# A change to a kernel

A Trainium2 kernel in raw Bass. Each change is traced through the code before it is run; then its result is given, and at the end why.

## The inputs

From the reference program:

~~~python
kernel_name = 'mk_gps_d1_gnn_r8_1a441d'
~~~

The reference program's inputs, by name, type and shape:

~~~text
x: float32 [6250, 256]
src: int32 [100000]
dst: int32 [100000]
L0_gnn_weight: float32 [256, 256]
L0_gnn_attn_l: float32 [4, 64]
L0_gnn_attn_r: float32 [4, 64]
L0_mix_w_qkv: float32 [1536, 256]
L0_mix_w_out: float32 [256, 512]
L0_mix_b_out: float32 [256]
L0_ffn_router_w1: float32 [256, 128]
L0_ffn_router_b1: float32 [128]
L0_ffn_router_w2: float32 [128, 6]
L0_ffn_router_b2: float32 [6]
L0_ffn_expert_w1: float32 [6, 256, 256]
L0_ffn_expert_b1: float32 [6, 256]
L0_ffn_expert_w2: float32 [6, 256, 256]
L0_ffn_expert_b2: float32 [6, 256]
L0_ffn_expert_w3: float32 [6, 256, 256]
L0_ffn_expert_b3: float32 [6, 256]
~~~

## The kernel

This version passes the check below. Parts that the changes do not touch are left out, as marked.

~~~python
import concourse.bass as bass
from concourse import mybir
from contextlib import ExitStack
FP32 = mybir.dt.float32
FP32R = mybir.dt.float32r
I32 = mybir.dt.int32
ALU = mybir.AluOpType
ACT = mybir.ActivationFunctionType
AX = mybir.AxisListType
N, D = 6250, 256
GH, GC = 4, 64
MH, MC = 8, 64
MI = MH * MC
E, F, RH = 6, 256, 128
EPS = 1e-5
P = 125
T = N // P
KC = D // 128
CH = 5
CHUNKS = T // CH
XB, XS = 5, 3
PR = T // 2
KB, VB, LAG = 4, 3, 3
XTW = D + GH
GW = D + 2 * GH
SQ = MC + 1
Q = 10
SIZES = (4, 5, 4, 4, 3, 3, 2)
ENDS = tuple(sum(SIZES[:g + 1]) for g in range(len(SIZES)))
GROUPS = len(SIZES)
RB = 4
SLOTS = 5
S = 128
HB = 2
REG = N + S
EP = 8
NT = (N + E * (S - 1)) // S
PAIRS = NT // HB
U = 14
U1 = 10
EL, SETS = 1, 4
ROW = D + 6
C_NMR, C_R, C_W, C_TOK, C_POS = D, D + 1, D + 2, D + 4, D + 5
ALL = 2 * PAIRS
AHEAD = 8
YB = 7
CB = 6
SKIP = 1 << 20
LW = KC * F
EW = 3 * LW
ROUNDS = 3 * E
AL_STEPS, R_STEPS = 6, 21
ROUTE_STEPS = (0, 1, 9, 15)
ROUTE = {end - 1: g for g, end in enumerate(ENDS)}
STATS_AT = {c: max(0, -(-(CH * c - 7) // 2)) for c in range(2, CHUNKS)}
PREP_EPS, PREP_BO, PREP_W = 1, 15, 20
POOL_C = 17
def group_of(i):
    return next(g for g in range(GROUPS) if i < ENDS[g])
def tiles_of(g):
    return range(2 * (ENDS[g] - SIZES[g]), 2 * ENDS[g])
def gps_layer(nc, x, src, dst, w_kv, w_q, w_oT, b_out, w_g, a_l, a_r, rw1, rb1, rw2, rb2,
              ew1, eb1, ew2, eb2, ew3, eb3, out):
    ctx = ExitStack()
    with ctx:
        def sb(name, shape, dt=FP32):
            return ctx.enter_context(nc.sbuf_tensor(name, shape, dt))
        def sem(name):
            return ctx.enter_context(nc.semaphore(name))
        def placed(name, shape, dt=FP32):
            at = -(-nc.sbuf_base // 32) * 32
            return sb(name, shape, dt), at
        def over(name, shape, at, dt=FP32):
            return nc.alloc_sbuf_tensor_at(name, shape, dt, offset=at)[:, :]
        xt_tab = nc.dram_tensor("xt_tab", (N, GW), FP32, kind="Internal").ap()
        tab0 = nc.dram_tensor("tab0", (E * REG + S, ROW), FP32, kind="Internal").ap()
        tab1 = nc.dram_tensor("tab1", (E * REG + S, ROW), FP32, kind="Internal").ap()
        wt_h = nc.dram_tensor("wt_h", (E, 128, EW), FP32, kind="Internal").ap()
        wt_l = nc.dram_tensor("wt_l", (E, 128, EW), FP32, kind="Internal").ap()
# ... lines 80 to 86 left out
        (wkv_h, wkv_h_at), (wkv_l, wkv_l_at) = [placed(f"wkv_{q}", [128, KC, 2 * MI], FP32R) for q in "hl"]
        (wg_h, wg_h_at), (wg_l, wg_l_at) = [placed(f"wg_{q}", [128, KC, GW], FP32R) for q in "hl"]
        (x_h, x_h_at), (x_l, x_l_at) = [placed(f"x_{q}", [128, T, KC, 128], FP32R) for q in "hl"]
        rw1_sb = sb("rw1_sb", [128, KC, RH])
# ... lines 91 to 102 left out
        staged = sb("staged", [128, 6 * D])
        mix_h, mix_l = wg_h[:, :, 0:D], wg_l[:, :, 0:D]
        xc = [rows[0:P, at:at + CH * D].rearrange("p (g n) -> p g n", g=CH)
              for rows, at in ((xring, 0), (xring, CH * D), (gsum_sb, 0), (gsum_sb, CH * D), (work, 3 * MI))]
# ... lines 107 to 161 left out
        NTT = NT
# ... lines 163 to 181 left out
        WT = HB * KC * S
        xe = staged[:, 0:2 * HB * D].rearrange("p (a b n) -> p a b n", a=2, b=HB)
        def halves(rows, at):
            return rows[:, at:at + WT].rearrange("p (b c n) -> p b c n", b=HB, c=KC)
        def rows_of(rows, at):
            return rows[:, at:at + HB * F].rearrange("p (b n) -> p b n", b=HB)
# ... lines 188 to 196 left out
        kv_ps = [ctx.enter_context(nc.psum_tensor(f"kv_ps{b}", [128, 2 * MI], FP32)) for b in range(2)]
        pt = [ctx.enter_context(nc.psum_tensor(f"pt{b}", [128, 512], FP32)) for b in range(2)]
        xt_ps = ctx.enter_context(nc.psum_tensor("xt_ps", [128, 512], FP32))
        d_ps = ctx.enter_context(nc.psum_tensor("d_ps", [128, 512], FP32))
        def quad(bank):
            return bank[:, 0:WT].rearrange("p (b c n) -> p b c n", b=HB, c=KC)
        def two_rows(bank):
            return bank[:, 0:HB * F].rearrange("p (b n) -> p b n", b=HB)
        banks = [kv_ps[b][:, 512 * h:512 * h + 512] for b in range(2) for h in range(2)]
        k_ps, v_ps = [banks[0], banks[2], pt[0][:, :], xt_ps[:, :]], [banks[1], banks[3], pt[1][:, :]]
        ma_ps = [two_rows(banks[b]) for b in range(2)]
        rh_ps = banks[2]
        lg_ps = [bank[0:P, 0:Q * EP].rearrange("p (g e) -> p g e", g=Q) for bank in (xt_ps, banks[3])]
        rk_ps = d_ps[0:P, 0:2 * EP].rearrange("p (k e) -> p k e", k=2)
        a_ps = [kv_ps[0][:, 2 * D * b:2 * D * (b + 1)].rearrange("p (b n) -> p b n", b=2) for b in range(2)]
        m_ps = [kv_ps[1][:, 512 * c:512 * c + D] for c in range(KC)]
        tin_ps, th1_ps, th2_ps = quad(pt[0]), quad(pt[1]), quad(xt_ps)
        l1_ps, l2_ps = two_rows(banks[0]), two_rows(banks[1])
        l3_ps = [two_rows(banks[2 + b]) for b in range(2)]
# ... lines 216 to 239 left out
        step_done, lgx_ready, ex2_done, d_ready, ex3_done = (sem("step_done"), sem("lgx_ready"), sem("ex2_done"),
                                                        sem("d_ready"), sem("ex3_done"))
        oh_ready, rk_done, row_ready = sem("oh_ready"), sem("rk_done"), sem("row_ready")
# ... lines 243 to 258 left out
        STORE = 16 * 2
        WIDE = (slice(0, 112), slice(112, P))
        def loaded(c):
            return x_in[c % XB], 64 * (c // XB + 1) - (32 if c % XB == 0 else 0)
        def cv_tile(r):
            return 2 + 5 * r // 2
        def scattered(g):
            return 16 * sum(2 * SIZES[a] for a in range(g % RB, g + 1, RB))
        def stored(g):
            return 32 * sum(SIZES[a] for a in range(g % RB, g + 1, RB))
        def experts(engine, regs, n):
            k, j = n // PAIRS, n % PAIRS
            part = regs[(n // EL) % SETS]
            if j == 0:
                engine.wait_ge(e_done, k + 1)
            engine.load(part, tab_e[0:1, k, j * HB:(j + EL) * HB])
            return [engine.snap(reg, min_val=0, max_val=E - 1) for reg in part]
        def expert_regs(engine, name):
            return [[engine.alloc_register(f"{name}{h}_{i}") for i in range(EL * HB)] for h in range(SETS)]
        def tiles(engine, regs, step):
            es = {}
            for n in range(-1, ALL + 2):
                if has(n) and n % EL == 0:
                    for i, e in enumerate(experts(engine, regs, n)):
                        es[n + i // HB, i % HB] = e
                step(n, es)
        def turn(n):
            return n // U
        def has(n):
            return 0 <= n < ALL
        def added(n):
            return z_out[n % YB], 16 * HB * (n // YB + 1)
        def copied(n):
            return second_out[n % CB], 16 * HB * (n // CB + 1)
# ... lines 293 to 295 left out
            def chunks(w):
                return w.rearrange("(c p) n -> p c n", p=128)
            def wide(to, frm, signal):
                for part in WIDE:
                    sp.dma_start(to[part], frm[part]).then_inc(signal, 16)
            def put(r):
                e, at = r // 3, (r % 3) * LW
                for tab, half in ((wt_h, cv_h[r % 2].bitcast(FP32)), (wt_l, cv_l[r % 2])):
                    sp.dma_start(tab[e, :, at:at + LW], half).then_inc(cv_out[r % 2], 16)
            def take(r):
                sp.dma_start(cv_raw[r % 2].rearrange("p (c n) -> p c n", c=KC),
                             (ew1, ew2, ew3)[r % 3][r // 3].rearrange("(c p) n -> p c n", p=128)).then_inc(raw_in[r % 2], 16)
            def load_x(c):
                for part in (slice(0, 3), slice(3, CH)):
                    wide(xc[c % XB][:, part, :], x_t[:, c * CH + part.start:c * CH + part.stop, :], x_in[c % XB])
# ... lines 311 to 346 left out
            def load_x2(i):
                wide(x2in[:, i % SLOTS, :, :], x_t[:, 2 * i:2 * i + 2, :], x2_in[i % SLOTS])
# ... lines 349 to 377 left out
            def fill_up(k):
                tab = (tab0, tab1)[k]
                sp.load(end_regs, fill[0:1, k, 0:E])
                for reg in end_regs:
                    end = sp.snap(reg, min_val=0, max_val=(E - 1) * REG + N)
                    sp.dma_start(tab[bass.ds(end, S), :], skip_rows[:, :]).then_inc(fill_out[k], 16)
# ... lines 384 to 409 left out
        def _(pool):
# ... lines 411 to 416 left out
            def normal(t):
                c = t // CH
                if t % CH == 0:
                    pool.wait_ge(fin_done, 2 * c + 2)
                if t >= 4:
                    pool.wait_ge(pt_ready, t - 3)
                at = c % 2 * CH + t % CH
                pool.tensor_scalar(xn[:, t % 4, :], xc[c % XB][:, t % CH, :], rs[:, at:at + 1], nmr[:, at:at + 1],
                                   ALU.mult, ALU.add).then_inc(xn_ready, 1)
            def kv_lower(part):
                half, c = part // 2, part % 2
                cols = slice(half * MI, half * MI + MI)
                pool.wait_ge(kv_hd, half + 1)
                pool.tensor_tensor(wkv_l[:, c, cols], kv_raw[:, c, cols], wkv_h[:, c, cols].bitcast(FP32),
                                   ALU.subtract).then_inc(kv_ld, 1)
            def kv_centre(part):
                half, c = part // 2, part % 2
                cols = slice(half * MI, half * MI + MI)
                kv_v = kv_raw[:, c, cols].rearrange("p (h n) -> p h n", n=MC)
                pool.wait_ge(mean_done, part + 1)
                pool.tensor_tensor(kv_v, kv_v, kv_mean[:, c, half * MH:half * MH + MH].unsqueeze(2).to_broadcast([128, MH, MC]),
                                   ALU.add).then_inc(kv_c, 1)
# ... lines 439 to 464 left out
            pool.iota(ebase[:, :, :], pattern=[[0, 2], [REG, EP]], base=0, channel_multiplier=0,
                      allow_small_or_imprecise_dtypes=True).then_inc(pool_c, 1)
            pool.memset(oh[:, :, :, :], 0.0).then_inc(pool_c, 1)
            pool.memset(carry[:, :, 1:Q], 1.0).then_inc(pool_c, 1)
            pool.memset(carry[:, :, 0:1], 0.0).then_inc(pool_c, 1)
            pool.iota(desc[:, :], pattern=[[-1, EP]], base=EP, channel_multiplier=0,
                      allow_small_or_imprecise_dtypes=True).then_inc(pool_c, 1)
            pool.iota(tok_all[:, :], pattern=[[1, T]], base=0, channel_multiplier=T).then_inc(pool_c, 1)
            pool.iota(jjs[:, :], pattern=[[S, NTT]], base=0, channel_multiplier=0,
                      allow_small_or_imprecise_dtypes=True).then_inc(pool_c, 1)
            pool.iota(jj[:, :], pattern=[[1, NTT]], base=0, channel_multiplier=0,
                      allow_small_or_imprecise_dtypes=True).then_inc(pool_c, 1)
            pool.memset(skip_rows[:, 0:C_TOK], 0.0).then_inc(pool_c, 1)
            pool.iota(skip_rows[:, C_TOK:ROW].bitcast(I32), pattern=[[0, 2]], base=SKIP,
# ... lines 479 to 484 left out
            def second_rows(n):
                u = n % U
                pool.wait_ge(r_in[u], 16 * HB * (turn(n) + 1))
                if n >= CB:
                    pool.wait_ge(*copied(n - CB))
                for h in range(HB):
                    pool.indirect_dma_start(
                        out=tab1, out_offset=bass.IndirectOffsetOnAxis(
                            ap=rb[u][:, h, C_POS:C_POS + 1].bitcast(I32), axis=0),
                        in_=rb[u][:, h, :], in_offset=None, bounds_check=E * REG - 1, oob_is_err=False
                    ).then_inc(second_out[n % CB], 16)
            def add_rows(n):
                u = n % U
                for h in range(HB):
                    pool.wait_ge(y_done, n * HB + h + 1)
                    pool.indirect_dma_start(
                        out=out, out_offset=bass.IndirectOffsetOnAxis(
                            ap=rb[u][:, h, C_TOK:C_TOK + 1].bitcast(I32), axis=0),
                        in_=yw[n % YB][:, h, :], in_offset=None, bounds_check=N - 1, oob_is_err=False, compute_op=ALU.add
                    ).then_inc(z_out[n % YB], 16)
# ... lines 505 to 516 left out
        def _(act):
            def stdev(c):
                part = slice(c % 2 * CH, c % 2 * CH + CH)
                act.wait_ge(ag_done, (c + 1) * CH)
                act.activation(sd[:, part], mv[:, part, 1], ACT.Sqrt, bias=eps_sb[0:P, 0:1]).then_inc(sd_done, 1)
            def upper(i):
                act.wait_ge(pt_ready, 2 * i + 2)
                act.activation(x_h[:, 2 * i:2 * i + 2, :, 0:P], quad(pt[i % 2])[:, :, :, 0:P], ACT.Copy).then_inc(xh_ready, 1)
            def table(t):
                act.wait_ge(xt_ready, t + 1)
                c = t // CH
                if t % CH == 0 and c >= XS:
                    act.wait_ge(xt_out[c % XS], STORE * (c // XS))
                act.activation(xts[c % XS][:, t % CH, :], banks[t % 4][0:P, 0:GW], ACT.Copy).then_inc(xts_done, 1)
# ... lines 531 to 533 left out
            act.wait_ge(wg_c, 1)
            act.activation(wg_h[:, :, :], wg_raw, ACT.Copy).then_inc(wg_hd, 1)
            upper(0)
            stdev(1)
# ... lines 538 to 550 left out
            def square(t, half):
                act.wait_ge((k_ready, v_ready)[half], t + 1)
                ins = act.activation(sq[t % 2][:, half * MH:(half + 1) * MH, 0:MC],
                                     (k_ps[t % KB], v_ps[t % VB])[half][0:P, :].rearrange("p (h n) -> p h n", n=MC), ACT.Square)
                return ins
            def exps():
                act.activation(al[:, 2, :, :], al[:, 1, :, :], ACT.Exp).then_inc(ex_done, 1)
# ... lines 558 to 586 left out
            for c in range(KC):
                act.wait_ge(m_done, c + 1)
                act.activation(mix_h[:, c, :], m_ps[c], ACT.Copy).then_inc(mh_done, 1)
            def relu(i):
                act.wait_ge(rh_done, i + 1)
                act.activation(rhT[:, :], rh_ps[:, 0:2 * P], ACT.Relu, bias=rb1_sb[:, 0:1]).then_inc(rhT_done, 1)
            def stdev2(i):
                part = slice(i % 2 * 2, i % 2 * 2 + 2)
                act.wait_ge(ag2_done, 2 * i + 2)
                act.activation(sd[:, part], mv[:, part, 1], ACT.Sqrt, bias=eps_sb[0:P, 0:1]).then_inc(sd2_done, 1)
            def normal2(i):
                g, q = group_of(i), i % 2
                act.wait_ge(fin2_done, 2 * i + 2)
                if i >= 2:
                    act.wait_ge(t2_done, i - 1)
                for h in range(2):
                    row = xr[g % RB][:, 2 * i + h - tiles_of(g)[0], :]
                    act.activation(xnr[:, q, h, :], row[:, 0:D], ACT.Identity, bias=row[:, C_NMR:C_NMR + 1],
                                   scale=row[:, C_R:C_R + 1]).then_inc(xn2_done, 1)
            def evict2(i):
                act.wait_ge(t2_done, i + 1)
                act.activation(xTr[:, :, :, 0:P], quad(pt[i % 2])[:, :, :, 0:P], ACT.Copy).then_inc(xT2_done, 1)
            def step(i):
                if i < PR:
# ... lines 611 to 615 left out
                if 0 <= i - 1 < PR:
                    evict2(i - 1)
                if i - 2 in ROUTE:
                    b = ROUTE[i - 2]
                    n = 2 * SIZES[b]
                    act.wait_ge(lgx_ready, b + 1)
                    act.activation(lg[:, 2, 0:n, :], lg[:, 1, 0:n, :], ACT.Exp).then_inc(ex2_done, 1)
                if i - 3 in ROUTE:
                    b = ROUTE[i - 3]
                    n = 2 * SIZES[b]
                    act.wait_ge(d_ready, b + 1)
# ... lines 627 to 631 left out
            def normal(n):
                act.wait_ge(r_in[n % U], 16 * HB * (turn(n) + 1))
                for h in range(HB):
                    row = rb[n % U][:, h, :]
                    act.activation(xe[:, n % 2, h, :], row[:, 0:D], ACT.Identity,
                                   bias=row[:, C_NMR:C_NMR + 1], scale=row[:, C_R:C_R + 1]).then_inc(xe_done, 1)
            def third_bias(n, es):
                if n >= YB:
                    act.wait_ge(*added(n - YB))
                for h in range(HB):
                    w = C_W + n // PAIRS
                    act.activation(yw[n % YB][:, h, :], b3_sb[:, bass.ds(es[n, h] * D, D)], ACT.Copy,
                                   scale=rb[n % U][:, h, w:w + 1]).then_inc(b3w_ready, 1)
# ... lines 645 to 661 left out
        def _(dve):
            done = [0]
            def link(ins):
                done[0] += 1
                ins.then_inc(prep, 1)
                dve.wait_ge(prep, done[0])
            def bc(ap, n):
                return ap.unsqueeze(len(ap.shape)).to_broadcast([*ap.shape, n])
# ... lines 670 to 682 left out
            def finish(c):
                part = slice(c % 2 * CH, c % 2 * CH + CH)
                dve.wait_ge(sd_done, c + 1)
                if c >= 2:
                    dve.wait_ge(xn_ready, (c - 1) * CH)
                dve.reciprocal(rs[:, part], sd[:, part]).then_inc(fin_done, 1)
                dve.wait_ge(fin_done, 2 * c + 1)
                dve.scalar_tensor_tensor(nmr[:, part], mv[:, part, 0], -1.0, rs[:, part], ALU.mult, ALU.mult).then_inc(fin_done, 1)
            def lower(i):
                dve.wait_ge(xh_ready, i + 1)
                dve.tensor_tensor(x_l[:, 2 * i:2 * i + 2, :, 0:P], quad(pt[i % 2])[:, :, :, 0:P],
                                  x_h[:, 2 * i:2 * i + 2, :, 0:P].bitcast(FP32), ALU.subtract).then_inc(xl_ready, 1)
            link(dve.memset(eps_sb[:, :], EPS))
# ... lines 696 to 707 left out
            dve.wait_ge(wg_hd, 1)
            dve.tensor_tensor(wg_l[:, :, :], wg_raw, wg_h[:, :, :].bitcast(FP32), ALU.subtract).then_inc(wg_ld, 1)
            dve.wait_ge(pool_c, 4)
            lower(0)
            stats(range(CH, 2 * CH))
            finish(1)
            def centre(part):
                half, c = part // 2, part % 2
                if part == 0:
                    dve.wait_ge(kv_in, 16)
                kv_v = kv_raw[:, c, half * MI:half * MI + MI].rearrange("p (h n) -> p h n", n=MC)
                mean_v = kv_mean[:, c, half * MH:half * MH + MH]
                link(dve.reduce_sum(mean_v, kv_v, axis=AX.X))
                dve.tensor_scalar(mean_v, mean_v, -1.0 / MC, None, ALU.mult).then_inc(mean_done, 1)
# ... lines 722 to 750 left out
                def al_link(ins):
                    n[0] += 1
                    ins.then_inc(al_step, 1)
                    dve.wait_ge(al_step, m * AL_STEPS + n[0])
# ... lines 755 to 765 left out
            def graph(m, part):
                b, at = m % 2, slice(m * CH, (m + 1) * CH)
                if part == 0:
                    dve.tensor_tensor(gp, xtg[:, b, :, 0:D].rearrange("p g (h n) -> p g h n", n=GC),
                                      bc(al[:, 3, :, :], GC), ALU.mult).then_inc(gp_done, 1)
                elif part == 1:
                    dve.wait_ge(gp_done, m + 1)
                    dve.tensor_tensor(g2, gp[:, :, 0:2, :], gp[:, :, 2:4, :], ALU.add).then_inc(g2_done, 1)
                else:
                    dve.wait_ge(g2_done, m + 1)
                    dve.tensor_tensor(gsum[:, at, :], g2[:, :, 0, :], g2[:, :, 1, :], ALU.add).then_inc(gs_done, 1)
            def piece(m, q):
                if q < 2:
                    weights(m, q)
                else:
                    graph(m, q - 2)
            def lower_cv(r):
                dve.wait_ge(cvh_done, r + 1)
                dve.tensor_tensor(cv_l[r % 2], cv_raw[r % 2], cv_h[r % 2].bitcast(FP32), ALU.subtract).then_inc(cvl_done, 1)
# ... lines 785 to 808 left out
            dve.wait_ge(dots_done, T)
            d_v = d_ps[:, :].rearrange("p (b n) -> p b n", b=MI // 128)
            for q in range(2):
                dve.tensor_copy(dotsT[MC * q:MC * (q + 1), :, MC * q:MC * (q + 1)],
# ... lines 813 to 819 left out
            def graph_rows(i):
                dve.wait_ge(x2_in[i % SLOTS], 32 * (i // SLOTS + 1))
                if i == 0:
                    dve.wait_ge(gs_done, CHUNKS)
                    dve.wait_ge(v_ready, T)
                if i >= 2:
                    dve.wait_ge(x2_done, i - 1)
                for h in range(2):
                    last = dve.tensor_tensor(y2[i % 2][:, h, :].rearrange("p (h n) -> p h n", n=GC),
                                             x2in[:, i % SLOTS, h, :].rearrange("p (h n) -> p h n", n=GC),
                                             gsum[:, 2 * i + h, :].unsqueeze(1).to_broadcast([P, GH, GC]), ALU.add)
                last.then_inc(y2_done, 1)
            graph_rows(0)
            for c in range(KC):
                dve.wait_ge(mh_done, c + 1)
                dve.tensor_tensor(mix_l[:, c, :], m_ps[c], mix_h[:, c, :].bitcast(FP32), ALU.subtract).then_inc(ml_done, 1)
            dve.wait_ge(pool_c, POOL_C)
            link(dve.tensor_copy(base[0:1, :, :], ebase[0:1, :, :]))
# ... lines 838 to 854 left out
            def finish2(i):
                g = group_of(i)
                at, part = 2 * i - tiles_of(g)[0], slice(i % 2 * 2, i % 2 * 2 + 2)
                row = xr[g % RB][:, at:at + 2, :]
                dve.wait_ge(sd2_done, i + 1)
                dve.reciprocal(row[:, :, C_R], sd[:, part]).then_inc(fin2_done, 1)
                dve.wait_ge(fin2_done, 2 * i + 1)
                dve.scalar_tensor_tensor(row[:, :, C_NMR], mv[:, part, 0], -1.0, row[:, :, C_R], ALU.mult, ALU.mult).then_inc(fin2_done, 1)
            def route(b, part):
                m = 2 * SIZES[b]
                row = xr[b % RB][:, 0:m, :]
                lgp = lg_ps[b % 2][:, 0:m, :]
                lg0, lg1, lg2, lg3 = [lg[:, i, 0:m, :] for i in range(4)]
                tws = [tw[:, i, 0:m] for i in range(8)]
                n = [b * R_STEPS + ROUTE_STEPS[part]]
                def link(ins):
                    n[0] += 1
                    ins.then_inc(step_done, 1)
                    dve.wait_ge(step_done, n[0])
                def choose(k, prob):
                    link(dve.reduce_max(tws[2 + k], prob, axis=AX.X))
                    link(dve.tensor_tensor(lg0, prob, bc(tws[2 + k], EP), ALU.is_equal))
                    link(dve.tensor_tensor(lg1, lg0, desc[:, :].unsqueeze(1).to_broadcast([P, m, EP]), ALU.mult))
                    link(dve.reduce_max(tws[6], lg1, axis=AX.X))
                    return dve.tensor_tensor(oh[:, k, :, 0:m].rearrange("p e g -> p g e"), lg1, bc(tws[6], EP), ALU.is_equal)
                if part == 0:
                    dve.wait_ge(lg_done, 2 * ENDS[b])
                    link(dve.reduce_max(tws[0], lgp, axis=AX.X))
                    dve.tensor_tensor(lg1, lgp, bc(tws[0], EP), ALU.subtract).then_inc(lgx_ready, 1)
                    dve.tensor_copy(row[:, :, C_TOK].bitcast(I32), tok_all[:, tiles_of(b)[0]:tiles_of(b)[0] + m])
                elif part == 1:
                    dve.wait_ge(ex2_done, b + 1)
                    link(dve.reduce_sum(tws[1], lg2, axis=AX.X))
                    link(dve.reciprocal(tws[1], tws[1]))
                    link(dve.tensor_tensor(lg3, lg2, bc(tws[1], EP), ALU.mult))
                    link(choose(0, lg3))
                elif part == 2:
                    link(dve.scalar_tensor_tensor(lg2, oh[:, 0, :, 0:m].rearrange("p e g -> p g e"), -4.0, lg3, ALU.mult, ALU.add))
                    link(choose(1, lg2))
                    dve.tensor_tensor(tws[4], tws[3], tws[2], ALU.subtract).then_inc(d_ready, 1)
                    dve.tensor_tensor_scan(cum[:, :, :, :].rearrange("p k e g -> p (k e g)"), carry[:, :, :].rearrange("p a g -> p (a g)"),
                                           oh[:, :, :, :].rearrange("p k e g -> p (k e g)"), 0.0, ALU.mult, ALU.add).then_inc(oh_ready, 1)
                else:
                    dve.wait_ge(ex3_done, b + 1)
                    link(dve.tensor_scalar(tws[7], tws[5], 1.0, None, ALU.add))
                    link(dve.reciprocal(row[:, :, C_W], tws[7]))
                    dve.tensor_tensor(row[:, :, C_W + 1], tws[5], row[:, :, C_W], ALU.mult)
                    dve.wait_ge(rk_done, b + 1)
                    got = cum[:, :, :, 0:m].bitcast(FP32)
                    link(dve.scalar_tensor_tensor(rk[:, :, :, 0:m], got, -1.0, bc(rk_ps, m), ALU.add, ALU.add))
                    link(dve.tensor_tensor(rk[:, :, :, 0:m], rk[:, :, :, 0:m], oh[:, :, :, 0:m], ALU.mult))
                    link(dve.reduce_sum(posf[:, :, 0:m], rk[:, :, :, 0:m].rearrange("p k e g -> p k g e"), axis=AX.X))
                    dve.tensor_copy(pos0[:, b % RB, 0:m], posf[:, 0, 0:m])
                    dve.tensor_copy(row[:, :, C_POS].bitcast(I32), posf[:, 1, 0:m]).then_inc(row_ready, 1)
                    link(dve.tensor_tensor(base[:, :, :], base[:, :, :], got[:, :, :, m - 1], ALU.add))
                if part < 3:
                    assert n[0] == b * R_STEPS + ROUTE_STEPS[part + 1], (part, n[0])
                else:
                    assert n[0] == (b + 1) * R_STEPS, n[0]
            for i in range(PR + 4):
                if i < PR:
                    mixed_rows(i)
                if 0 <= i - 1 < PR:
                    finish2(i - 1)
                if i + 1 < PR:
                    graph_rows(i + 1)
                for part, lag in ((3, 4), (1, 3), (2, 3), (0, 2)):
                    if i - lag in ROUTE:
                        route(ROUTE[i - lag], part)
            tn = [0]
            def tlink(ins):
                tn[0] += 1
                ins.then_inc(tstep, 1)
                dve.wait_ge(tstep, tn[0])
            dve.wait_ge(cnt_done, 1)
            ends_ps = d_ps[0:1, 0:2 * EP].rearrange("p (k e) -> p k e", k=2)
            tlink(dve.tensor_tensor(cnt[:, :, :], ends_ps, ebase[0:1, :, :], ALU.subtract))
            dve.tensor_copy(fill[:, :, :], ends_ps).then_inc(fill_ready, 1)
            tlink(dve.tensor_scalar(nrm[:, 0, :, :], cnt[:, :, :], 1.0 / S, (S - 1) / (2.0 * S), ALU.mult, ALU.add))
            tlink(dve.tensor_scalar(nrm[:, 1, :, :], nrm[:, 0, :, :], float(1 << 23), None, ALU.add))
            tlink(dve.tensor_scalar(ntl, nrm[:, 1, :, :], -float(1 << 23), None, ALU.add))
            tlink(dve.tensor_scalar(coef[:, :, :], ntl[:, :, 0:E], -float(S), float(REG), ALU.mult, ALU.add))
            for level in range(3):
                to = scan[:, level + 1, :, pad:pad + EP] if level < 2 else ends[:, :, :]
                back = pad - (1 << level)
                tlink(dve.tensor_tensor(to, scan[:, level, :, pad:pad + EP], scan[:, level, :, back:back + EP], ALU.add))
            for k in range(2):
                tlink(dve.tensor_tensor(ge[:, k, :, :], bc(jj[:, :], E), ends[:, k, 0:E].unsqueeze(1).to_broadcast([1, NTT, E]), ALU.is_ge))
                tlink(dve.tensor_tensor(gn[:, k, :, :], ge[:, k, :, :], coef[:, k, :].unsqueeze(1).to_broadcast([1, NTT, E]), ALU.mult))
                tlink(dve.reduce_sum(tf[:, 0, k, :], gn[:, k, :, :], axis=AX.X))
                tlink(dve.tensor_tensor(tf[:, 1, k, :], tf[:, 0, k, :], jjs[:, :], ALU.add))
                dve.tensor_scalar(tab_row[:, k, :], tf[:, 1, k, :], float(E * REG), None, ALU.min).then_inc(tab_done, 1)
                tlink(dve.reduce_sum(tf[:, 2, k, :], ge[:, k, :, :], axis=AX.X))
                dve.tensor_scalar(tab_e[:, k, :], tf[:, 2, k, :], float(E - 1), None, ALU.min).then_inc(e_done, 1)
            dve_e = expert_regs(dve, "dve_e")
            dve.wait_ge(be_in, 32)
            def plus_bias(rows, outp, layer, n, es, finished):
                for h in range(HB):
                    dve.tensor_tensor(rows[:, h, :], outp[:, h, :], be[layer][:, bass.ds(es[n, h] * F, F)], ALU.add).then_inc(finished, 1)
            def weighted(n):
                dve.wait_ge(l3_done, n + 1)
                dve.wait_ge(b3w_ready, (n + 1) * HB)
                for h in range(HB):
                    w = C_W + n // PAIRS
                    dve.scalar_tensor_tensor(yw[n % YB][:, h, :], l3_ps[n % 2][:, h, :], rb[n % U][:, h, w:w + 1], yw[n % YB][:, h, :],
                                             ALU.mult, ALU.add).then_inc(y_done, 1)
            def step(n, es):
                if has(n):
                    dve.wait_ge(l1_done, n + 1)
                    plus_bias(hs1, l1_ps, 0, n, es, hs1_done)
                if has(n - 1):
                    dve.wait_ge(l2_done, n)
                    plus_bias(hs2, l2_ps, 1, n - 1, es, hs2_done)
                if has(n + 1):
                    dve.wait_ge(in_h_done, n + 2)
                    dve.tensor_tensor(in_l, tin_ps, in_h.bitcast(FP32), ALU.subtract).then_inc(in_l_done, 1)
                if has(n):
                    dve.wait_ge(h1_h_done, n + 1)
                    dve.scalar_tensor_tensor(h1_l, th1_ps, 0.0, h1_h.bitcast(FP32), ALU.max, ALU.subtract).then_inc(h1_l_done, 1)
                if has(n - 2):
                    weighted(n - 2)
                if has(n - 1):
                    dve.wait_ge(h2_h_done, n)
                    dve.scalar_tensor_tensor(h2_l, th2_ps, 0.0, h2_h.bitcast(FP32), ALU.max, ALU.subtract).then_inc(h2_l_done, 1)
            tiles(dve, dve_e, step)
        @block.tensor
        def _(pe):
            pe.wait_ge(pool_c, 4)
            def turn_in(i):
                for h in range(2):
                    pe.wait_ge(xn_ready, 2 * i + h + 1)
                    if h == 0 and i >= 2:
                        pe.wait_ge(xl_ready, i - 1)
                    for c in range(KC):
                        last = pe.transpose(quad(pt[i % 2])[:, h, c, 0:P], xn[:, (2 * i + h) % 4, c * 128:(c + 1) * 128], ident[0:P, 0:P])
                    last.then_inc(pt_ready, 1)
            def product(outp, t, w_h, w_l):
                for c in range(KC):
                    pe.matmul(outp, x_h[:, t, c, :], w_h(c), start=c == 0, stop=False)
                    pe.matmul(outp, x_h[:, t, c, :], w_l(c), start=False, stop=False)
                for c in range(KC):
                    last = pe.matmul(outp, x_l[:, t, c, :], w_h(c), start=False, stop=c == KC - 1)
                return last
            turn_in(0)
            pe.wait_ge(wg_ld, 1)
            for i in range(PR):
                if i + 1 < PR:
                    turn_in(i + 1)
                pe.wait_ge(xl_ready, i + 1)
                for t in (2 * i, 2 * i + 1):
                    if t >= 4:
                        pe.wait_ge(xts_done, t - 3)
                    product(banks[t % 4][:, 0:GW], t, lambda c: wg_h[:, c, :], lambda c: wg_l[:, c, :]).then_inc(xt_ready, 1)
            def dots(t):
                pe.wait_ge(ks_ready, t + 1)
                pe.wait_ge(vs_ready, t + 1)
                for q in range(MI // 128):
                    at = slice(q * 128, (q + 1) * 128)
                    last = pe.matmul(d_ps[:, at], vs[t % VB][:, at], ks[t % VB][:, at], start=False, stop=t == T - 1,
                                     skip_group_check=True)
                last.then_inc(dots_done, 1)
            pe.wait_ge(kv_ld, 4)
            pe.wait_ge(xts_done, T)
            for t in range(T):
                if t >= KB:
                    pe.wait_ge(ks_ready, t - KB + 1)
                product(k_ps[t % KB], t, lambda c: wkv_h[:, c, 0:MI], lambda c: wkv_l[:, c, 0:MI]).then_inc(k_ready, 1)
                if t >= VB:
                    pe.wait_ge(vs_ready, t - VB + 1)
                product(v_ps[t % VB], t, lambda c: wkv_h[:, c, MI:2 * MI], lambda c: wkv_l[:, c, MI:2 * MI]).then_inc(v_ready, 1)
                if t == 0:
                    pe.wait_ge(prep, PREP_W)
                    pe.matmul(d_ps[:, :], vs[2][:, 0:128], ks[2], start=True, stop=False, skip_group_check=True).then_inc(dz_done, 1)
                if t >= LAG:
                    dots(t - LAG)
            for t in range(T - LAG, T):
                dots(t)
            pe.wait_ge(w3_in, W3)
            pe.wait_ge(dT_done, 3)
            pe.wait_ge(ks_ready, T)
            pe.wait_ge(sqv_done, T)
            for b in range(2):
                for q in range(2):
                    last = pe.matmul(a_ps[b][:, q, :], dotsT[:, 2 * b + q, :], woT_sb[:, 2 * b + q, :], start=True, stop=True)
                last.then_inc(a_done, 1)
            def mix_weights(c, b):
                for q in (2 * b, 2 * b + 1):
                    last = pe.matmul(m_ps[c], wq_sb[:, q, c * 128:(c + 1) * 128], a_sb[:, q, :],
                                     start=q == 0, stop=q == MI // 128 - 1)
                return last
            pe.wait_ge(vs_ready, T)
            pe.wait_ge(as_first, 1)
            for c in range(KC):
                mix_weights(c, 0)
            pe.wait_ge(as_done, 1)
            for c in range(KC):
                mix_weights(c, 1).then_inc(m_done, 1)
            pe.wait_ge(ml_done, KC)
            def mix(i):
                if i >= 2:
                    pe.wait_ge(x2_done, i - 1)
                for h in range(2):
                    pe.matmul(ma_ps[i % 2][:, h, :], sel_hl[:, :], bo_hl[:, :], start=True, stop=False)
                    t = 2 * i + h
                    for c in range(KC):
                        pe.matmul(ma_ps[i % 2][:, h, :], x_h[:, t, c, :], mix_h[:, c, :], start=False, stop=False)
                        pe.matmul(ma_ps[i % 2][:, h, :], x_h[:, t, c, :], mix_l[:, c, :], start=False, stop=False)
                        last = pe.matmul(ma_ps[i % 2][:, h, :], x_l[:, t, c, :], mix_h[:, c, :], start=False, stop=c == KC - 1)
                last.then_inc(ma_done, 1)
            def turn_rows(i):
                if i >= 2:
                    pe.wait_ge(xT2_done, i - 1)
                for h in range(2):
                    pe.wait_ge(xn2_done, 2 * i + h + 1)
                    for c in range(KC):
                        last = pe.transpose(quad(pt[i % 2])[:, h, c, 0:P], xnr[:, i % 2, h, c * 128:(c + 1) * 128], ident[0:P, 0:P])
                last.then_inc(t2_done, 1)
            def hidden(i):
                pe.wait_ge(xT2_done, i + 1)
                if i > 0:
                    pe.wait_ge(rhT_done, i)
                for c in range(KC):
                    last = pe.matmul(rh_ps[:, 0:2 * P], rw1_sb[:, c, :], xTr[:, :, c, 0:P], start=c == 0, stop=c == KC - 1)
                last.then_inc(rh_done, 1)
            def logits(i):
                g = group_of(i)
                lgp = lg_ps[g % 2]
                at = 2 * i - tiles_of(g)[0]
                if at == 0:
                    if g >= 2:
                        pe.wait_ge(lgx_ready, g - 1)
                    pe.matmul(lgp, ones[0:1, 0:P].bitcast(FP32), rb2_sb[0:1, :].unsqueeze(1).to_broadcast([1, Q, EP]), start=True, stop=False,
                              skip_group_check=True)
                pe.wait_ge(rhT_done, i + 1)
                for h in range(2):
                    pe.matmul(lgp[:, at + h, :], rhT[:, h * P:(h + 1) * P], rw2_sb[:, :], start=False, stop=True,
                              skip_group_check=True).then_inc(lg_done, 1)
            def ranks(b):
                m = 2 * SIZES[b]
                pe.wait_ge(oh_ready, b + 1)
                pe.matmul(rk_ps, tri[:, :], cum[:, :, :, m - 1], start=True, stop=False)
                last = pe.matmul(rk_ps, ones[:, :].bitcast(FP32), base[:, :, :], start=False, stop=True)
                last.then_inc(rk_done, 1)
            pe.wait_ge(pool_c, POOL_C)
            mix(0)
            for i in range(PR + 4):
                if i + 1 < PR:
                    mix(i + 1)
                if 0 <= i - 2 < PR:
                    hidden(i - 2)
                if 0 <= i - 1 < PR:
                    turn_rows(i - 1)
                if i - 4 in ROUTE:
                    ranks(ROUTE[i - 4])
                if 0 <= i - 2 < PR:
                    logits(i - 2)
            pe.wait_ge(step_done, GROUPS * R_STEPS)
            pe.matmul(d_ps[0:P, 0:2 * EP], ones[:, :].bitcast(FP32), base[:, :, :].rearrange("p k e -> p (k e)"), start=True, stop=True).then_inc(cnt_done, 1)
            pe.wait_ge(we_in, 32 * E)
            pe_e = expert_regs(pe, "pe_e")
            def turned(outp, rows):
                for h in range(HB):
                    for c in range(KC):
                        last = pe.transpose(outp[:, h, c, :], rows[:, h, c * 128:(c + 1) * 128], ident[:, :])
                return last
            def expert_layer(outp, layer, hi, lo, e):
                at = e * EW + layer * LW
                for c in range(KC):
                    w = bass.ds(at + c * F, F)
                    pe.matmul(outp, hi[:, c, :], we_h[:, w], start=c == 0, stop=False)
                    pe.matmul(outp, hi[:, c, :], we_l[:, w], start=False, stop=False)
                    last = pe.matmul(outp, lo[:, c, :], we_h[:, w], start=False, stop=c == KC - 1)
                return last
            def step(n, es):
                if has(n):
                    pe.wait_ge(in_l_done, n + 1)
                    for h in range(HB):
                        last = expert_layer(l1_ps[:, h, :], 0, in_h[:, h, :, :], in_l[:, h, :, :], es[n, h])
                    last.then_inc(l1_done, 1)
                if has(n - 1):
                    pe.wait_ge(h1_l_done, n)
                    for h in range(HB):
                        last = expert_layer(l2_ps[:, h, :], 1, h1_h[:, h, :, :], h1_l[:, h, :, :], es[n - 1, h])
                    last.then_inc(l2_done, 1)
                if has(n + 1):
                    pe.wait_ge(xe_done, (n + 2) * HB)
                    turned(tin_ps, xe[:, (n + 1) % 2, :, :]).then_inc(tin_done, 1)
                if has(n):
                    pe.wait_ge(hs1_done, (n + 1) * HB)
                    turned(th1_ps, hs1).then_inc(th1_done, 1)
                if has(n - 2):
                    m = n - 2
                    pe.wait_ge(h2_l_done, m + 1)
                    if m >= 2:
                        pe.wait_ge(y_done, (m - 1) * HB)
                    for h in range(HB):
                        last = expert_layer(l3_ps[m % 2][:, h, :], 2, h2_h[:, h, :, :], h2_l[:, h, :, :], es[m, h])
                    last.then_inc(l3_done, 1)
                if has(n - 1):
                    pe.wait_ge(hs2_done, n * HB)
                    turned(th2_ps, hs2).then_inc(th2_done, 1)
            tiles(pe, pe_e, step)
def kernel(**inputs):
    import numpy as np
    import concourse.bacc as bacc
    from concourse.bass_utils import run_bass_kernel_spmd as run
    wqkv = np.asarray(inputs["L0_mix_w_qkv"])
    given = {
        "x": inputs["x"], "src": inputs["src"], "dst": inputs["dst"],
        "w_kv": wqkv[MI:].T, "w_q": wqkv[:MI], "w_oT": np.asarray(inputs["L0_mix_w_out"]).T,
        "b_out": inputs["L0_mix_b_out"], "w_g": inputs["L0_gnn_weight"],
        "a_l": inputs["L0_gnn_attn_l"], "a_r": inputs["L0_gnn_attn_r"],
        "rw1": inputs["L0_ffn_router_w1"], "rb1": inputs["L0_ffn_router_b1"],
        "rw2": inputs["L0_ffn_router_w2"], "rb2": inputs["L0_ffn_router_b2"],
        "ew1": inputs["L0_ffn_expert_w1"], "eb1": inputs["L0_ffn_expert_b1"],
        "ew2": inputs["L0_ffn_expert_w2"], "eb2": inputs["L0_ffn_expert_b2"],
        "ew3": inputs["L0_ffn_expert_w3"], "eb3": inputs["L0_ffn_expert_b3"],
    }
    nc = bacc.Bacc("TRN2", target_bir_lowering=False, num_devices=1)
    arrays, aps = {}, []
    for name, a in given.items():
        a = np.ascontiguousarray(a)
        arrays[f"in_{name}"] = a
        aps.append(nc.dram_tensor(f"in_{name}", a.shape, mybir.dt.from_np(a.dtype), kind="ExternalInput").ap())
    out = nc.dram_tensor("out_x", (N, D), FP32, kind="ExternalOutput").ap()
    gps_layer(nc, *aps, out)
    r = run(nc, [arrays], core_ids=[0])
    return r.results[0]["out_x"]
~~~

## The check

Each version is built for the chip and then run in the instruction-level simulator with its race detector on. The run must end, and the outputs must be finite and agree with the reference within bounds. A version can fail by a data race, a semaphore race, a deadlock, NaN or inf, wrong values, a read of memory that it has not written, or a refusal by the build. The simulator fills memory that was never written with NaN and refuses most reads of bytes that still belong to an earlier tile.

## Change 1, to the kernel above

~~~diff
--- before.py
+++ after.py
@@ -1061,6 +1061,9 @@
                         pe.matmul(ma_ps[i % 2][:, h, :], x_h[:, t, c, :], mix_l[:, c, :], start=False, stop=False)
                         last = pe.matmul(ma_ps[i % 2][:, h, :], x_l[:, t, c, :], mix_h[:, c, :], start=False, stop=c == KC - 1)
                 last.then_inc(ma_done, 1)
+            def idle_products(count):
+                for i in range(count):
+                    pe.matmul(d_ps[:, F:2 * F], wg_h[:, 0, 0:128], mix_h[:, 1, :], start=True, stop=True)
             def turn_rows(i):
                 if i >= 2:
                     pe.wait_ge(xT2_done, i - 1)
@@ -1102,6 +1105,8 @@
                     mix(i + 1)
                 if 0 <= i - 2 < PR:
                     hidden(i - 2)
+                if any(i - lag in ROUTE for lag in (3, 4, 5)):
+                    idle_products(8)
                 if 0 <= i - 1 < PR:
                     turn_rows(i - 1)
                 if i - 4 in ROUTE:
~~~

### Trace

1. Hunks.
- Hunk 1 adds `idle_products(count)`: PE matmuls into `d_ps[:, F:2 * F]`, columns 256 to 511 on 128 partitions, from `wg_h[:, 0, 0:128]` and `mix_h[:, 1, :]`, with `start=True, stop=True`. It has no wait and no increment.
- Hunk 2 calls `idle_products(8)` between `hidden(i - 2)` and `turn_rows(i - 1)` when `i - 3`, `i - 4` or `i - 5` is in `ROUTE`.

2. Operands. `wg_h` is FP32R `[128, KC, GW]`, and `mix_h` is `wg_h[:, :, 0:D]`, so the stationary operand is 128x128 and the moving one 128x256. The output is 128x256 fp32, 1 KiB inside one bank. TensorE may write PSUM, so the form is legal.

3. Are the operand bytes written? ACT writes `mix_h[:, c, :]` and increments `mh_done`. DVE waits for `mh_done` before writing `mix_l` and incrementing `ml_done`, and PE holds at `pe.wait_ge(ml_done, KC)`. `wg_h[:, 0, 0:128]` is the first half of `mix_h[:, 0, :]`. Both reads follow their writers.

4. When do the calls run? `ENDS` is 4, 9, 13, 17, 20, 23, 25, so the `ROUTE` keys are 3, 8, 12, 16, 19, 22, 24. The first calls are at i = 6, 7, 8, a middle set is 15, 16, 17, and the last are 25, 26, 27, 28, since the loop ends at 28. `ranks(b)` runs at key + 4: 7, 12, 16, 20, 23, 26, 28.

5. Does `start=True` spoil a sum in `d_ps`? The Trainium skill's PSUM page says it clears the written-bits of the whole bank on the touched quadrants, not the data. The dots sum ended at `stop=t == T - 1`, and its copies are behind `pe.wait_ge(dT_done, 3)`. `ranks` issues its two matmuls back to back, with no idle product between them. The final count matmul has its own `start=True`. The values in columns 0 to 15 therefore survive in arithmetic terms.

6. Who else uses this bank? `rk_ps = d_ps[0:P, 0:2 * EP]` is columns 0 to 15 of the same bank, in all four quadrants that an idle product writes. DVE reads it in route part 3: `dve.wait_ge(rk_done, b + 1)`, then `link(dve.scalar_tensor_tensor(rk[:, :, :, 0:m], got, -1.0, bc(rk_ps, m), ALU.add, ALU.add))`. Does PE wait for that read before the lag-5 call?

7. First trip, b = 0. At i = 7 PE issues `ranks(0)`, which sets `rk_done` to 1, then `logits(5)`. At i = 8 it runs `mix(9)`, which waits `x2_done` 8, and `hidden(6)`, which waits `xT2_done` 7 and `rhT_done` 6; then come eight idle products. DVE's part 3 for b = 0 is in its trip 7, after `mixed_rows(7)`, `finish2(6)` and `graph_rows(8)`. The body of `mixed_rows` is left out, but its call stands ahead of the route call. `xT2_done` 7 needs `evict2(6)`, hence `finish2(6)`, also ahead of the route. None of these waits shows that the read of `rk_ps` is over.

8. Trip 27 is barer. At i = 26 PE issues `ranks(5)` (22 + 4), then `logits(24)`, which waits `rhT_done` 25. At i = 27 `mix(28)` and `hidden(25)` are skipped, and 22 + 5 = 27 calls `idle_products(8)`. `rhT_done` comes from ACT's `relu(24)`, behind `hidden(24)`. Nothing from DVE after `rk_done` 6 is awaited, while DVE starts its `rk_ps` read on that same increment and must first finish its part 3 chain.

9. Could disjoint columns save it? The PSUM page states that a TensorE write and a VectorE read in one bank and quadrant collide even at disjoint columns, and asks for a guard by bank and quadrant. Columns 256 to 511 against 0 to 15 are thus an unordered bank conflict. In the passing code the next writer of the bank is `ranks(b + 1)`, behind `oh_ready` b + 2. DVE issues that scan after part 3 of b, and part 3 of b has already waited on the linked `rk` result, so that write is ordered.

10. Remaining places. `wg_h` is now read after the last `mix(24)`; whether a later load reuses `wg_h_at` is decided in left-out lines and stays unjudged. The count read `ends_ps` follows every idle product through `cnt_done`. No wait is added, so no deadlock arises.

11. Forecast: the arithmetic would survive, but PE writes the bank of `rk_ps` while DVE may be reading it, with no semaphore between them at i = 8, 13, 17, 21, 24 and 27. A data race on the `d_ps` bank is met first.

Verdict before the run: it fails with a data race (chance of passing: 17 in 100).

### Result

The version failed with a data race.

~~~text
PsumBankConflict: PSUM bank conflict (core 0): PE WRITE(d_ps) and the earlier DVE READ(d_ps) both use PSUM bank 7, partitions 0-31, and nothing orders them: the earlier instruction is DVE instruction #592 and engine PE is only synchronized with DVE instructions through #586.
Prior Instruction I-7154 : DVE TensorScalarPtr wait:S[rk_done]>=1 out=[dt.float32@rk_set:[[160, 125], [10, 16], [1, 8]]] in=[dt.float32@cum_set:[[160, 125], [10, 16], [1, 8]], -1, dt.float32@d_ps_set:[[512, 125], [1, 16], [0, 8]]] op0=AluOpType.add reverse0=False op1=AluOpType.add reverse1=False apply_transpose=False is_tensor_scalar_addr=False is_scalar_tensor_tensor=True is_tensor_tensor_scan=False negate_second_output=False  update:S[step_done]++1
Current Instruction I-11664 :  PE Matmult out=[dt.float32@d_ps_set+256:[[512, 128], [1, 256]]] in=[dt.float32r@wg_h_set+264:[[528, 128], [1, 256]], dt.float32r@wg_h_set:[[528, 128], [1, 128]]] start_tensor_calc=True stop_tensor_calc=True tile_size=(128, 128) tile_position=(0, 0) 
~~~

## Trying a fix

Steps 6 to 8 found this fault. In bank 7 the earlier DVE #592, waiting for `rk_done` 1, is the read of `rk_ps` (`d_ps_set`); PE writes `d_ps_set+256`, synchronized with DVE only through #586. Each idle call must await the read for the latest `ranks`, including trip 28.

~~~diff
--- before.py
+++ after.py
@@ -1107,4 +1107,7 @@
                     hidden(i - 2)
                 if any(i - lag in ROUTE for lag in (3, 4, 5)):
+                    ranked = sum(end + 3 < i for end in ENDS)
+                    if ranked:
+                        pe.wait_ge(step_done, (ranked - 1) * R_STEPS + ROUTE_STEPS[3] + 3)
                     idle_products(8)
                 if 0 <= i - 1 < PR:
~~~

The third link of route part 3 is the `rk_ps` read, so `step_done` 18 at trip 8, and 123 at trips 27 and 28, proves it over. Every `step_done` increment is chained behind the previous one, so later ones do not race the wait. The read needs only `ranks` of an earlier PE trip, so a deadlock is unlikely. The main risk is a left-out line that reuses `wg_h` after the last `mix`. Chance of passing: 80 in 100.

The patched version passed the check.

The pass confirms that the `step_done` wait orders the bank's writes, and that the left-out lines do not clash with the late `wg_h` reads; it was not run on a chip. This cures the fault and gives up overlap with the start of part 3. "Each idle call" is too wide: trips 6 and 7 have no earlier `ranks`. "needs only `ranks`" is false: part 3 also waits for `ex3_done`.

## Why change 1 failed

The deciding rule is the Trainium skill's PSUM page: engines must be ordered per bank and quadrant, whatever the columns. Before the change, `ranks` was the only PE writer of this bank in the routing loop, and `oh_ready` ordered each one behind the previous read. On a chip the page reports `PSUM_COLLISION` and mostly wrong data for the reader when the accesses overlap; no chip run is shown.

The trace in hindsight. The forecast was right. Steps 6, 7 and 9 decided it, and step 7's trip 8 for b = 0 is the pair that the message names.

Step 11 is incomplete where it says "at i = 8, 13, 17, 21, 24 and 27". Trip 28 belongs too: 28 - 4 = 24 is in `ROUTE`, its idle products precede `ranks(6)` and its `oh_ready` wait, and no wait on DVE stands between `ranks(5)` and those products. The patched version guards that trip as well, but no run tested it alone.

Step 7 set aside the body of `mixed_rows`, which is left out; the result settles that no wait there orders the read.

To carry over. When PE matmuls are added to a PSUM bank that another engine also reads or writes, check that every such access in that bank and quadrant is ordered against the new write, even at disjoint columns, and follow what the neighbouring PE waits really reach on the other engine's queue.
